# A change to a kernel

A Trainium2 kernel in raw Bass. Each change is traced through the code before it is run; then its result is given, and at the end why.

## The inputs

From the reference program:

~~~python
kernel_name = 'mk_adaln_d1_jaxref_r4_04c994'
~~~

The reference program's inputs, by name, type and shape:

~~~text
L0_attn_hidden_states: float32 [4, 512, 512]
L0_attn_Wq: float32 [512, 384]
L0_attn_Wk: float32 [512, 384]
L0_attn_Wv: float32 [512, 768]
L0_attn_Wa: float32 [512, 6]
L0_attn_Wb: float32 [512, 6]
L0_attn_Wg: float32 [512, 768]
L0_attn_Wo: float32 [768, 512]
L0_attn_conv_wq: float32 [384, 4]
L0_attn_conv_wk: float32 [384, 4]
L0_attn_conv_wv: float32 [768, 4]
L0_attn_A_log: float32 [6]
L0_attn_dt_bias: float32 [6]
L0_attn_norm_weight: float32 [128]
L0_ffn_w_gate: float32 [2048, 512]
L0_ffn_w_up: float32 [2048, 512]
L0_ffn_w_down: float32 [512, 2048]
L0_c: float32 [4, 512]
L0_wmod: float32 [512, 3072]
~~~

## The kernel

This version passes the check below. Parts that the changes do not touch are left out, as marked.

~~~python
import numpy as np
import concourse.bass as bass
from concourse import mybir
NB, SEQ, D, H, DK, DV, FF = 4, 512, 512, 6, 64, 128, 2048
NS = SEQ // 128
HEADS = [0, 2, 4, 1, 3, 5]
EPS = 1e-5
NT1 = 19
CONSTS = ["ident", "SG", "LE", "CH0", "CH1"]
def constants():
    i = np.arange(128)
    r, c = i[:, None], i[None, :]
# ... lines 13 to 30 left out
    later = (r64 > c64).astype(np.float32)
# ... lines 32 to 37 left out
def build(nc, x, W1, cw, dtb, alog, nw, Wo, cT, wmod, wg, cst, out):
# ... lines 39 to 41 left out
    def at(off, shape, dt=f32):
        names[0] += 1
        n = 4
        for s in shape[1:]:
            n *= s
        assert off % 32 == 0 and off + n <= 229216, (off, n)
        return nc.alloc_sbuf_tensor_at(f"t{names[0]}", shape, dt, offset=off)
# ... lines 49 to 51 left out
        def new(self, shape, dt=f32):
            n = 4
            for s in shape[1:]:
                n *= s
            t = at(self.p, shape, dt)
            self.p += (n + 31) // 32 * 32
            return t
    scrU = nc.dram_tensor("scrU", (16, 128, 15, 128), f32).ap()
    scrA = nc.dram_tensor("scrA", (NS, 96, 32, 32), f32).ap()
    scrP = nc.dram_tensor("scrP", (NS, 96, 32, 32), f32).ap()
    scrX = nc.dram_tensor("scrX", (NB, SEQ, D), f32).ap()
    scrN = nc.dram_tensor("scrN", (NB, SEQ, D), f32).ap()
    M = Map(16384)
    NC_ = len(CONSTS) * 128
    NX = NC_ + 512 + 256 + 192
    cs = M.new([128, NX + 8])
    C = {n: cs[:, i * 128:(i + 1) * 128] for i, n in enumerate(CONSTS)}
    sel = cs[0:4, NC_:NC_ + 512]
    selp = cs[0:4, NC_ + 512:NC_ + 768]
    within, later, above = (cs[:, NC_ + k:NC_ + k + 64] for k in (768, 832, 896))
    epsc, onec, halves = cs[:, NX:NX + 1], cs[:, NX + 1:NX + 2], cs[:, NX + 2:NX + 4]
    ident = C["ident"]
    cwt = M.new([128, 12, 4])
    nwt = M.new([128, 1])
    dtbt, nexpA = M.new([128, H]), M.new([128, H])
    modT = M.new([128, 4, 4, NB])
# ... lines 78 to 84 stand in the diff
    st6 = M.new([128, 2, 6])
    kT = M.new([128, 3, 2, 8, 128])
    P = M.new([128, NS, 24, 128])
    top = M.p
    A_ = Map(top)
# ... lines 90 to 93 left out
    Wlo = [A_.new([128, 4, 128], f32r) for _ in range(2)]
    Y = [A_.new([128, SEQ]) for _ in range(2)]
    O = [A_.new([128, SEQ]) for _ in range(3)]
# ... lines 97 to 120 stand in the diff
    Wearly = [at(e_off + i * 2048, [128, 4, 128], f32r) for i in range(4)]
# ... lines 122 to 125 left out
    B_ = Map(top)
    S = B_.new([128, NB * 3, 128])
# ... lines 128 to 133 left out
    PAT = [B_.new([128, H, 128]) for _ in range(2)]
# ... lines 135 to 179 left out
    PSt = nc.alloc_psum_tensor("ps", [128, 8, 512], f32)
    def bank(i):
        return PSt[:, i, :]
# ... lines 183 to 190 left out
    def sem(name):
        if name not in sems:
            sems[name] = nc.alloc_semaphore(name)
        return sems[name]
    def at_least(tok):
        return sem(tok[0]), tok[1]
    plan, count = [], {}
    def step(kind, **f):
        f["kind"] = kind
        plan.append(f)
        return f
    def tick(name, by=1):
        count[name] = count.get(name, 0) + by
        return name, count[name]
# ... lines 205 to 211 stand in the diff
    low_done = []
# ... lines 213 to 234 left out
    def release(i, tok):
        bank_free[i] = tok
# ... lines 237 to 247 left out
    next(nrm)
# ... lines 249 to 257 stand in the diff
    while 0 not in low_done:
# ... lines 259 to 284 left out
    wh.update(n=1, ring=2, free={0: last_k, 1: last_k})
    pairs = {"n": 0, "free": [("a_mod", 16), ("a_mod", 16)]}
    def take():
        p = pairs["n"] % 2
        pairs["n"] += 1
        return p, pairs["free"][p]
    def pfree(p, tok):
        pairs["free"][p] = tok
    def k_stage():
        p, free = take()
        step("gates", p=p, free=free)
        pfree(p, ("v_gates", 1))
        step("table", set="silu_and_others")
# ... lines 298 to 318 stand in the diff
            step("inv_gm", u=4 * s + w)
    def inverse_1(s):
        if s == 0:
            inv_gms(0)
            yield
        step("table", set="natural_log_exp_and_others")
        if s == 0:
            step("k2_log")
            p, free = take()
            step("sums", p=p, free=free)
            pfree(p, ("a_sums", 1))
        for w in range(4):
            u = 4 * s + w
            if w % 2 == 0:
                p, free = take()
            step("inv_exp", u=u, bank=4 + 2 * p + w % 2, free=free)
            if w % 2:
                pfree(p, ("a_iexp", u + 1))
        step("table", set="silu_and_others")
        if s < 3:
            inv_gms(s + 1)
        yield
        for w in range(4):
            u = 4 * s + w
            p, free = take()
            step("inv_kk", u=u, p=p, free=free)
# ... lines 345 to 360 stand in the diff
            if w:
                p, free = take()
                step("merge_b", u=4 * s + w - 1, p=p, free=free)
                pfree(p, tick("v_mg", 2))
            if w < 4:
                p, free = take()
# ... lines 367 to 378 stand in the diff
            return False
        return len(lane[0]) < 5 or made[lane[0][3]] >= lane[0][4]
    def begin(now):
        for l, lane in enumerate(lanes):
# ... lines 383 to 385 left out
    def side(l, n=99):
        while running[l] and left[l] and n:
            left[l] -= 1
            n -= 1
            if next(running[l][2], "end") == "end":
                running[l] = None
                if due(lanes[l], slot):
                    running[l] = lanes[l].pop(0)
                    left[l] += 1
# ... lines 395 to 404 left out
    for n, tile in enumerate(tile_seq):
        for b in range(4):
# ... lines 407 to 427 left out
            else:
                y = ys["n"] % 2
                step("conv_in", j=3 + tile, bank=i, done=t, y=y, n=ys["n"], tap=tap)
# ... lines 431 to 437 stand in the diff
                a = tick("a_cout")
                ys["n"] += 1
            tail_of(o, a, tile, b)
# ... lines 441 to 453 stand in the diff
    step("phase_b")
# ... lines 455 to 470 left out
        p, free = take()
        step(kind, u=u, p=p, free=free)
# ... lines 473 to 639 left out
    def unit(u):
        return u // 4, u % 4
# ... lines 642 to 647 stand in the diff
    def kbatch(b):
# ... lines 649 to 678 left out
    def sync(e):
# ... lines 680 to 684 left out
        def load_mod(r):
            i = MODS[r]
            if r >= 2:
                e.wait_ge(sem("mod_mm"), r - 1)
# ... lines 689 to 693 left out
        for st in plan:
# ... lines 695 to 698 left out
                e.dma_start(cs[:, 0:128], cst[:, 0:128]).then_inc(sem("d_id"), 16)
                e.dma_start(cs[:, NX:NX + 8], cst[:, NX:NX + 8]).then_inc(sem("d_id"), 16)
# ... lines 701 to 731 left out
            elif kind == "inv2_load":
# ... lines 733 to 741 stand in the diff
                xx, lane = st["x"], st["lane"]
# ... lines 743 to 755 stand in the diff
# ... lines 756 to 843 left out
    def tensor(e):
        def mm(o, l, r_, start, stop):
            return e.matmul(o, l, r_, start=start, stop=stop, skip_group_check=True)
        def mm3(o, lh, ll, rh, rl, first, stop):
            mm(o, lh, rh, first, False)
            mm(o, ll, rh, False, False)
            return mm(o, lh, rl, False, stop)
        def tr(o, i, idn):
# ... lines 852 to 875 stand in the diff
                if n == 0:
                    e.wait_ge(sem("d_id"), 32)
# ... lines 878 to 881 left out
                t.then_inc(sem("tr"), 1)
# ... lines 883 to 888 left out
                    e.wait_ge(sem("p_lo"), 4 * b + k + 1)
# ... lines 890 to 892 left out
            elif kind == "gates":
                e.wait_ge(sem("v_ab"), 4)
                e.wait_ge(*at_least(st["free"]))
                for u in range(16):
                    p, c = place(u)
                    t = tr(bank(4 + 2 * st["p"])[:, u * 12:u * 12 + 12],
# ... lines 899 to 910 stand in the diff
# ... lines 911 to 913 left out
                e.wait_ge(sem("v_g"), 1)
# ... lines 915 to 917 left out
            elif kind == "inv_exp":
                u = st["u"]
# ... lines 920 to 931 stand in the diff
                e.wait_ge(sem("a_ksi"), 4)
# ... lines 933 to 938 left out
                t.then_inc(sem("kk"), 1)
            elif kind == "merge_a":
# ... lines 941 to 947 stand in the diff
                        q = slice(64 * c + 32, 64 * c + 64)
                        t = mm(PSt[64 * c:64 * c + 32, 4 + 2 * p + c, h_ * 32:h_ * 32 + 32], Am[q, s, w * 6 + h_, :],
                               P[q, s, w * 6 + h_, q], True, True)
                t.then_inc(sem("merge_a"), 1)
            elif kind == "merge_b":
# ... lines 953 to 955 left out
                e.wait_ge(sem("v_tp"), 2 * u + 2)
# ... lines 957 to 963 stand in the diff
                e.wait_ge(sem("v_gn"), 10)
                if st["free"]:
                    e.wait_ge(*at_least(st["free"]))
                mm(bank(st["bank"]), selp[:, b * 128:(b + 1) * 128], gnat[:, 0, :], True, True).then_inc(sem("grow"), 1)
            elif kind == "gate_row":
# ... lines 969 to 971 left out
                mm(bank(st["bank"]), sel[:, b * 128:(b + 1) * 128], gnat[:, 1, :], True, True).then_inc(sem("grow"), 1)
# ... lines 973 to 1018 left out
            elif kind == "rec_x":
                u = st["u"]
                pp = place(u)[0]
                e.wait_ge(sem("v_prep"), u + 1)
# ... lines 1023 to 1029 stand in the diff
                            q = slice(64 * par, 64 * par + 64)
                            t = mm(PSt[64 * half:64 * half + 64, par, m * 128:m * 128 + 128],
# ... lines 1032 to 1132 left out
    def scalar(e):
        def act(o, i, f, **kw):
            return e.activation(o, i, f, **kw)
# ... lines 1136 to 1146 left out
        for st in plan:
# ... lines 1148 to 1154 left out
            elif kind == "norm":
                n = st["n"]
                if n < 16:
                    if n == 0:
                        e.wait_ge(sem("d_id"), 32)
                    e.wait_ge(sem("v_aggr"), n + 1)
                    stat(order[n], n, "a_st")
            elif kind == "mod":
                b, k = st["b"], st["k"]
# ... lines 1164 to 1170 stand in the diff
                    bias=modT[:, 0, k, b:b + 1]).then_inc(sem("a_mod"), 1)
# ... lines 1172 to 1179 left out
            elif kind in ("conv", "conv_in"):
# ... lines 1181 to 1185 left out
                if kind == "conv":
# ... lines 1187 to 1193 stand in the diff
                    if st["n"] >= 2:
                        e.wait_ge(sem("a_cout"), st["n"] - 1)
                    else:
                        e.wait_ge(sem("v_tap"), 36)
                    act(Y[st["y"]][:, :], bank(st["bank"]), ACT.Copy, scale=cwt[:, j, 3:4]).then_inc(sem("a_conv"), 1)
# ... lines 1199 to 1201 left out
                e.wait_ge(sem("v_tap"), 3 * st["tap"])
# ... lines 1203 to 1220 left out
            elif kind == "k_silu":
                b = st["b"]
# ... lines 1223 to 1228 stand in the diff
                e.wait_ge(sem("a_k2"), 1)
                act(rk[:, :, :], z2[:, :, :], ACT.Exp, scale=-0.5).then_inc(sem("a_k2"), 1)
            elif kind == "inv_exp":
# ... lines 1232 to 1236 left out
                e.wait_ge(sem("inv_g"), u + 1)
# ... lines 1238 to 1243 left out
            elif kind == "inv_kk":
# ... lines 1245 to 1249 left out
                for c in range(2):
                    q = slice(64 * c + 32, 64 * c + 64)
                    act(Am[q, s, w * 6:w * 6 + 6, :], Ab[u % 2][q, :, 0:32], ACT.Copy).then_inc(sem("a_am"), 1)
# ... lines 1253 to 1263 stand in the diff
                    e.wait_ge(sem(f"d_scrU{o}"), count[f"d_scrU{o}"])
                e.wait_ge(sem("proj"), final["proj"])
                e.wait_ge(sem("merge_b"), final["merge_b"])
# ... lines 1267 to 1271 left out
                act(gaB[:, b, :], bank(st["bank"]), ACT.Copy).then_inc(sem("a_grow"), 1)
# ... lines 1273 to 1278 left out
                act(gbB[:, b, :], bank(st["bank"]), ACT.Copy).then_inc(sem("a_grow"), 1)
            elif kind == "split_wo":
                n = st["n"]
                w_, wh_ = Wot[:, 2 * n:2 * n + 2, :], Woh[:, 2 * n:2 * n + 2, :]
# ... lines 1283 to 1351 left out
            elif kind == "norm_c" and st["n"] >= 3 and st["n"] - 3 < st["total"]:
                i = st["first"] + st["n"] - 3
                u = order[i]
# ... lines 1355 to 1361 stand in the diff
                if i % 2:
# ... lines 1363 to 1377 left out
                act(SI[n % 2][:, :], bank(st["bank"]), ACT.Silu).then_inc(sem("a_si"), 1)
# ... lines 1379 to 1384 left out
    def vector(e):
        def tt(o, a, b, op):
            return e.tensor_tensor(o, a, b, op)
        def ts(o, a, s1, s2, o1, o2):
            if s2 is None:
                return e.tensor_scalar(o, a, s1, None, o1)
            return e.tensor_scalar(o, a, s1, s2, o1, o2)
        def stats(u, slot_, src, n, name):
            if n >= 2:
                e.wait_ge(sem(name + "aggr"), n - 1)
            e.bn_stats(st6[:, slot_, :], src).then_inc(sem(name + "bn"), 1)
# ... lines 1396 to 1398 left out
        for st in plan:
# ... lines 1400 to 1406 stand in the diff
                    i = n - 1
                    u = order[i]
                    e.wait_ge(sem("a_st"), 2 * i + 2)
                    if i >= 2:
                        e.wait_ge(sem("tr"), i - 1)
                    ts(XN[i % 2][:, :], X[i % 4][:, :], mv[:, u, 0:1], rs[:, u:u + 1], ALU.subtract,
                       ALU.mult).then_inc(sem("v_xn"), 1)
# ... lines 1414 to 1433 stand in the diff
                ts(gnat[:, n, :], gnat[:, n, :], 0.25, None, ALU.max, None).then_inc(sem("v_gn"), 1)
                ts(sgn[:, n, :], src, 0.0, 2.0, ALU.is_ge, ALU.mult).then_inc(sem("v_gn"), 1)
                e.wait_ge(sem("v_gn"), k + 3)
                ts(sgn[:, n, :], sgn[:, n, :], -1.0, None, ALU.add, None).then_inc(sem("v_gn"), 1)
                e.wait_ge(sem("v_gn"), k + 4)
                tt(gnat[:, n, :], gnat[:, n, :], sgn[:, n, :], ALU.mult).then_inc(sem("v_gn"), 1)
# ... lines 1440 to 1449 left out
            elif kind == "conv":
                j, b, tap_ = st["j"], st["b"], st["tap"]
                yy, p_ = Y[tap_ % 2], bank(st["bank"])
# ... lines 1453 to 1455 left out
                                           yy[:, d + 1:SEQ], ALU.mult, ALU.add).then_inc(sem("v_tap"), 1)
                    e.wait_ge(sem("v_tap"), 3 * tap_ + d)
                e.scalar_tensor_tensor(kT[:, j, b // 2, :, 64 * (b % 2):64 * (b % 2) + 64], chunks(p_),
                                       cwt[:, j, 3:4], chunks(yy[:, :]), ALU.mult, ALU.add).then_inc(sem("v_tap"), 1)
            elif kind == "conv_tap":
                j, tap_, d = st["j"], st["tap"], st["d"]
                yy, p_ = Y[st["y"]][:, :], bank(st["bank"])
# ... lines 1463 to 1465 left out
                    e.wait_ge(sem("v_tap"), 3 * tap_ + d)
                e.scalar_tensor_tensor(yy[:, d + 1:SEQ], p_[:, 0:SEQ - d - 1], cwt[:, j, 2 - d:3 - d],
# ... lines 1468 to 1474 stand in the diff
                e.wait_ge(sem("gt"), 1)
                e.tensor_copy(zt[:, :, :].rearrange("p u c -> p (u c)"),
                              bank(4 + 2 * st["p"])[:, 0:192]).then_inc(sem("v_gates"), 1)
                sh = [128, 16, H]
                e.wait_ge(sem("v_gates"), 1)
                e.wait_ge(sem("d_small"), 64)
                tt(zt[:, :, 0:6], zt[:, :, 0:6], bc(dtbt[:, :], 1, sh), ALU.add).then_inc(sem("v_z"), 1)
# ... lines 1482 to 1490 left out
                tt(g[:, :, :], z3[:, :, :], bc(nexpA[:, :], 1, sh), ALU.mult).then_inc(sem("v_g"), 1)
                e.wait_ge(sem("v_g"), 1)
                e.tensor_copy(ghi[:, :, :], g[:, :, :]).then_inc(sem("v_g"), 1)
                e.wait_ge(sem("v_g"), 2)
                tt(glo[:, :, :], g[:, :, :], ghi[:, :, :].bitcast(f32), ALU.subtract).then_inc(sem("v_g"), 1)
            elif kind == "k2_sum":
                e.wait_ge(sem("k2"), 16)
# ... lines 1498 to 1519 left out
            elif kind == "inv_kk":
                u, p = st["u"], st["p"]
                e.wait_ge(sem("kk"), u + 1)
# ... lines 1523 to 1528 left out
                e.scalar_tensor_tensor(Ab[u % 2][:, :, :].rearrange("p (a m) t -> p a (m t)", a=2),
                                       PSt[:, 4 + 2 * p:6 + 2 * p, 0:192], -1.0,
# ... lines 1531 to 1536 stand in the diff
                s, w = unit(u)
                e.wait_ge(sem("merge_b"), u + 1)
                for c in range(2):
                    q, w_ = slice(64 * c, 64 * c + 32), slice(64 * c + 32, 64 * c + 64)
                    e.tensor_copy(P[q, s, w * 6:w * 6 + 6, w_],
                                  PSt[q, 4 + 2 * p + c, 0:192].rearrange("p (h t) -> p h t", h=6)).then_inc(sem("v_mg"), 1)
            elif kind == "merge_a":
# ... lines 1544 to 1555 stand in the diff
                e.wait_ge(sem("proj"), final["proj"])
                e.wait_ge(sem("merge_b"), final["merge_b"])
# ... lines 1558 to 1579 left out
            elif kind == "pr_kq":
# ... lines 1581 to 1584 left out
                e.tensor_scalar(QN[:, u % 2, :].rearrange("p (a m) -> p m a", a=2),
                                bank(4 + 2 * p)[:, 192:198].rearrange("p (m a) -> p m a", a=2), 128.0 * EPS * DK, None,
                                ALU.mult).then_inc(sem("v_qn"), 1)
                e.wait_ge(sem("a_pexp"), u + 1)
# ... lines 1589 to 1595 stand in the diff
                           PSt[q, 4 + 2 * p:6 + 2 * p, 0:192].rearrange("p a (m t) -> p a m t", m=3),
                           heads(Eb[:, :, :])[q, :, :, :], ALU.mult)
# ... lines 1598 to 1670 left out
            elif kind == "norm_c":
# ... lines 1672 to 1679 left out
                if n >= 3 and n - 3 < st["total"] and n % 2:
                    i = st["first"] + n - 3
# ... lines 1682 to 1688 stand in the diff
# ... lines 1689 to 1703 left out
                tt(GF[:, :], bank(st["bank"]), SI[n % 2][:, :], ALU.mult).then_inc(sem("v_gf"), 1)
# ... lines 1705 to 1708 left out
            elif kind == "down":
# ... lines 1710 to 1715 left out
                    e.tensor_copy(ya(u), bank(st["bank"])).then_inc(sem("v_y"), 1)
                else:
                    e.wait_ge(sem("v_y"), 16 * (q - 1) + 4 * b + s + 1)
                    tt(ya(u), bank(st["bank"]), ya(u), ALU.add).then_inc(sem("v_y"), 1)
                if q == NG - 1:
                    k = 4 * b + s
                    e.wait_ge(sem("v_y"), 16 * q + k + 1)
                    tt(ya(u), ya(u), gbB[:, b, :], ALU.mult).then_inc(sem("v_yo"), 1)
                    if u == 15:
                        e.wait_ge(sem("v_yo"), 16)
# ... lines 1726 to 1748 stand in the diff
            if newest:
                e.wait_ge(*at_least(newest[0]))
        def signal(ins, name):
            done[name] = done.get(name, 0) + 1
            newest[:] = [(name, done[name])]
            ins.then_inc(sem(name), 1)
        for st in plan:
            kind = st["kind"]
            if kind == "mod":
                b, k = st["b"], st["k"]
# ... lines 1759 to 1818 stand in the diff
                e.wait_ge(sem("proj"), final["proj"])
                e.wait_ge(sem("merge_b"), final["merge_b"])
                e.wait_ge(sem("a_cout"), final["a_cout"])
# ... lines 1822 to 1832 stand in the diff
                in_order()
                signal(e.tensor_tensor(Wol[:, 2 * n:2 * n + 2, :], Wot[:, 2 * n:2 * n + 2, :],
                                Woh[:, 2 * n:2 * n + 2, :].bitcast(f32), ALU.subtract), "p_wo")
            elif kind == "pr_gm":
# ... lines 1837 to 1839 left out
                sh = [128, H, 64]
# ... lines 1841 to 1850 left out
            elif kind == "rec_x":
                u = st["u"]
                pp = place(u)[0]
# ... lines 1854 to 1860 stand in the diff
                in_order()
# ... lines 1862 to 1902 left out
    with nc.Block() as block:
        @block.sync
        def _(e):
# ... lines 1906 to 1958 left out
~~~

## The check

Each version is built for the chip and then run in the instruction-level simulator with its race detector on. The run must end, and the outputs must be finite and agree with the reference within bounds. A version can fail by a data race, a semaphore race, a deadlock, NaN or inf, wrong values, a read of memory that it has not written, or a refusal by the build. The simulator fills memory that was never written with NaN and refuses most reads of bytes that still belong to an earlier tile. The race detector takes semaphore waits and drains, with what follows from them, as order. Queue order serves between TensorE's matmuls and transposes, except in the row-tile case below; on another engine it does not order a compute instruction's write after an earlier compute instruction's read, whatever the distance. It also counts as data races, when nothing orders them, two engines on one PSUM bank and 32-partition quadrant, reads included; two matmuls from different row tiles of one tiling mode into one bank and quadrant; and two Pool instructions in which different Q7 cores both read or both write the same 16 partitions, the cores being counted from each operand's start partition. A wait on an engine's compute instruction covers its earlier compute instructions. Most reads of SBUF or PSUM bytes last written under another tensor's name are refused, padding included.

## Change 1, to the kernel above

~~~diff
--- before.py
+++ after.py
@@ -78,7 +78,7 @@
     gnat = M.new([4, 2, D])
     g, beta, br, rk, EGR, glo = (M.new([128, 16, H]) for _ in range(6))
     ghi, lbh, lbl = (M.new([128, 16, H], f32r) for _ in range(3))
-    LEr, SGr, IDr, ABr = (M.new([128, n], f32r) for n in (128, 128, 128, 64))
+    SGr, IDr, ABr = (M.new([128, n], f32r) for n in (128, 128, 64))
     EX = M.new([128, 4, 16, H])
     GC = M.new([128, 2, 16, 3])
     mv, rs = M.new([128, 16, 2]), M.new([128, 16])
@@ -97,24 +97,24 @@
     Am = A_.new([128, NS, 24, 32])
     EI = [A_.new([128, H, 64]) for _ in range(4)]
     Ab = [A_.new([128, H, 64]) for _ in range(2)]
-    EV, GMT = A_.new([128, H, 32]), A_.new([128, H, 32])
+    GMT = [A_.new([128, H, 32]) for _ in range(2)]
     k2_off = A_.p
-    K2 = [at(k2_off + i * 1536, [128, 3, 128]) for i in range(2)]
+    K2 = [at(k2_off + i * 1536, [128, 3, 128]) for i in range(4)]
     P_at = [top - (4 - i) * 12288 for i in range(4)]
     nAps = [at(P_at[1], [96, 2, 32, 32]), at(P_at[2], [96, 2, 32, 32])]
     Pps = [A_.new([96, 2, 32, 32]), at(P_at[3], [96, 2, 32, 32])]
     tmps = [at(P_at[1] + 8192, [96, 512]), at(P_at[2] + 8192, [96, 512])]
-    IG = [[at(P_at[0] + i * 3072 + k * 1536, [128, H, 64], f32r) for k in range(2)] for i in range(4)]
+    IG = [at(P_at[0] + i * 1536, [128, H, 64]) for i in range(8)]
     assert A_.p <= 229216, A_.p
     p_off = top - NS * 24 * 128 * 4
     S_ = Map(p_off)
-    wm = [S_.new([128, 4, 512]) for _ in range(2)]
-    modn = S_.new([4, 2, 512])
     X = [S_.new([128, D]) for _ in range(4)]
     XN = [S_.new([128, D]) for _ in range(2)]
+    wm, modn = [S_.new([128, 4, 512])], S_.new([4, 2, D])
+    wm.append(S_.new([128, 4, 512]))
+    sgn = S_.new([4, 2, D])
     HF = [S_.new([128, SEQ]) for _ in range(4)]
     cTt = S_.new([128, 4, 4])
-    sgn = S_.new([4, 2, D])
     assert S_.p <= top
     am_off = a_after_h + 11 * 2048
     e_off = am_off + 12288
@@ -205,7 +205,7 @@
     def bc(ap, axis, shape):
         return ap.unsqueeze(axis).broadcast_to(shape)
     order = [s * 4 + b for b in range(4) for s in range(4)]
-    tile_seq = [0, 9, 1, 10, 2, 11, 3, 12, 4, 13, 5, 14, 6, 7, 8]
+    tile_seq = [0, 1, 9, 2, 10, 11, 3, 12, 4, 13, 5, 6, 7, 8, 14]
     MODS = [0, 1, 3, 2, 4, 5]
     WSEQ = [0, 1, 2, 3] + [4 + n for n in tile_seq]
     step("setup")
@@ -249,9 +249,11 @@
     next(nrm)
     hw = [split_w(0), split_w(1)]
     for r in (0, 1):
-        step("mod_col", r=r, dst=r, bank=r)
-        release(r, tick("v_mod"))
+        step("mod_row", r=r, bank=r)
         step("load_mod", r=r + 2)
+    for r in (0, 1):
+        step("mod_turn", r=r, n=r, dst=r, bank=r)
+        release(r, tick("v_turn"))
     next(nrm)
     next(nrm)
     hw += [split_w(2), split_w(3)]
@@ -298,21 +300,27 @@
         for b in range(4):
             step("k_silu", b=b)
         yield
-        for r, dst in ((2, 2), (3, 0), (4, 3), (5, 1)):
-            p, free = take()
-            step("mod_row" if r % 2 else "mod_col", r=r, dst=dst, bank=4 + 2 * p, free=free)
-            pfree(p, tick("v_mod"))
-            if r < 4:
-                step("load_mod", r=r + 2)
-            yield
         p, free = take()
-        for u in range(16):
-            step("k2", u=u, p=p, free=free)
-            if u % 3 == 2:
+        for n in range(16):
+            step("k2", n=n, p=p, free=free)
+            if n % 8 == 7:
                 yield
         step("k2_sum", p=p)
         pfree(p, ("v_k2", 1))
-        yield
+    def late_mods():
+        for r in (2, 3, 4, 5):
+            p, free = take()
+            step("mod_row", r=r, bank=4 + 2 * p, free=free)
+            if r < 4:
+                step("load_mod", r=r + 2)
+            if r % 2:
+                step("mod_gate", r=r, n=r // 2 - 1)
+                pfree(p, ("v_mod", r + 1))
+            else:
+                yield
+                step("mod_turn", r=r, n=1 + r // 2, dst=1 + r // 2, bank=4 + 2 * p)
+                pfree(p, tick("v_turn"))
+            yield
     made = {"kk": 0, "v": 0, "p": 0}
     def inv_gms(s):
         for w in range(4):
@@ -345,16 +353,29 @@
             pfree(p, ("v_ab6", u + 1))
             made["kk"] = u + 1
             yield
-    def inverse_2(lane, x):
+    def inverse_2(lane, x, begin_after, end_after):
+        for _ in range(begin_after):
+            yield
         step("inv2_load", lane=lane, x=x)
-        for _ in range(8):
+        for _ in range(begin_after):
             yield
-        for j in range(31):
-            step("inv2_mul", lane=lane, x=x, j=j)
+        for i in range(31):
+            if lane == "p" and i == 20:
+                step("clear_p", s=0)
+            step("inv2_mul", lane=lane, x=x, i=i)
             yield
-            step("inv2_add", lane=lane, x=x, j=j)
+            step("inv2_add", lane=lane, x=x, i=i)
+            yield
+        for s_ in ((1,), (2, 3))[x]:
+            step("clear_p", s=s_)
+        for _ in range(end_after):
             yield
         step("inv2_store", lane=lane, x=x)
+        for _ in range(end_after):
+            yield
+        step("inv2_back", lane=lane, x=x)
+        for _ in range(end_after):
+            yield
         made[lane] = 1
     def merge(s):
         for w in range(5):
@@ -367,12 +388,13 @@
                 step("merge_a", u=4 * s + w, p=p, free=free)
                 pfree(p, tick("a_mg", 2))
             yield
-    lanes = [[(0, 1, k_stage()), (9, 1, inverse_1(0)), (14, 1, inverse_1(1)), (18, 1, inverse_1(2)),
-              (22, 1, inverse_1(3)), (0, 1, merge(0), "v", 1), (0, 1, merge(1)), (0, 1, merge(2), "p", 1),
-              (0, 1, merge(3))],
-             [(0, 3, inverse_2("v", 0), "kk", 8)],
-             [(0, 5, inverse_2("p", 1), "kk", 16)]]
-    running, left = [None] * 3, [0] * 3
+    lanes = [[(0, 2, k_stage()), (2, 2, inverse_1(0)), (4, 2, inverse_1(1)), (6, 2, inverse_1(2)),
+              (8, 2, inverse_1(3)), (0, 2, merge(0), "p", 1), (0, 2, merge(1)), (0, 2, merge(2), "v", 1),
+              (0, 2, merge(3))],
+             [(0, 5, inverse_2("v", 1, 2, 3), "kk", 16)],
+             [(0, 3, inverse_2("p", 0, 3, 3), "kk", 8)],
+             [(1, 1, late_mods())]]
+    running, left = [None] * 4, [0] * 4
     slot = 0
     def due(lane, now):
         if not lane or lane[0][0] > now:
@@ -431,7 +453,7 @@
                 tick("a_conv")
                 for k in range(3):
                     step("conv_tap", j=3 + tile, bank=i, y=y, tap=tap, d=k)
-                    side(1, 1)
+                left[1] = min(left[1], 1)
                 tap += 1
                 release(i, tick("v_tap", 3))
                 step("conv_out", y=y, o=o, tap=tap, free=o_free.get(o))
@@ -441,13 +463,12 @@
             if (n, b) == (14, 2):
                 p_end = count["proj"]
                 step("load_u", u=0)
-            side(0)
-            side(1)
-            side(2)
+            for l in (3, 0, 1, 2):
+                side(l)
             slot += 1
     while any(running) or any(lanes):
         begin(99)
-        for l in range(3):
+        for l in range(4):
             side(l)
     n_proj = count["proj"]
     step("table", set="natural_log_exp_and_others")
@@ -642,6 +663,10 @@
     def place(u):
         s, w = unit(u)
         return w // 2, 2 * s + w % 2
+    k2_order = [4 * s_ + 2 * p_ + c_ for p_ in range(2) for s_ in range(4) for c_ in range(2)]
+    def evict(u):
+        s, w = unit(u)
+        return Am[:, s, w * 6:w * 6 + 6, :]
     def kcols(u):
         p, c = place(u)
         return kT[:, :, p, c, :]
@@ -733,9 +758,8 @@
                 xx = st["x"]
                 e.wait_ge(sem("d_a0"), 256 * (xx + 1))
                 e.wait_ge(sem("d_a1"), 256 * (xx + 1))
-                e.wait_ge(sem("p_lo"), 16)
                 e.wait_ge(sem("v_gn"), 10)
-                e.wait_ge(sem("k2"), 16)
+                e.wait_ge(sem("v_turn"), 4)
                 for i in range(2):
                     e.dma_start(nAps[xx][:, i, :, :], scrA[2 * xx + i]).then_inc(sem(f"d_nap{xx}"), 16)
             elif kind == "inv2_store":
@@ -743,13 +767,15 @@
                 e.wait_ge(sem(lane + "_i2a"), 31)
                 for i in range(2):
                     e.dma_start(scrP[2 * xx + i], Pps[xx][:, i, :, :]).then_inc(sem(f"d_pp{xx}"), 16)
+            elif kind == "inv2_back":
+                xx = st["x"]
                 e.wait_ge(sem(f"d_pp{xx}"), 32)
                 for s in (2 * xx, 2 * xx + 1):
                     e.wait_ge(sem("p_pz"), s + 1)
                     for k in range(4):
                         q = slice(32 * k, 32 * k + 32)
                         e.dma_start(P[q, s, :, q],
-                                    scrP[s, k * 24:k * 24 + 24].rearrange("h c t -> c h t")).then_inc(sem(f"d_pin{s}"), 16)
+                                    scrP[s, k * 24:k * 24 + 24].rearrange("h c t -> c h t")).then_inc(sem(f"d_pin{xx}"), 16)
             elif kind == "load_u":
                 u = st["u"]
                 p, c = place(u)
@@ -852,24 +878,23 @@
             return e.transpose(o, i, idn)
         for st in plan:
             kind = st["kind"]
-            if kind == "mod_col":
+            if kind == "mod_row":
                 r = st["r"]
                 e.wait_ge(sem(f"d_wm{r % 2}"), 16 * (r // 2 + 1))
                 e.wait_ge(sem("a_set"), 1)
                 if r >= 2:
                     e.wait_ge(*at_least(st["free"]))
-                for c in range(4):
-                    for k in range(4):
-                        t = mm(bank(st["bank"])[:, 4 * c:4 * c + 4], wm[r % 2][:, k, c * 128:c * 128 + 128], cTt[:, k, :],
-                               c == 0 and k == 0, k == 3)
-                t.then_inc(sem("mod_mm"), 1)
-            elif kind == "mod_row":
-                r = st["r"]
-                e.wait_ge(sem(f"d_wm{r % 2}"), 16 * (r // 2 + 1))
-                e.wait_ge(*at_least(st["free"]))
                 for k in range(4):
                     t = mm(bank(st["bank"])[0:4, :], cTt[:, k, :], wm[r % 2][:, k, :], k == 0, k == 3)
                 t.then_inc(sem("mod_mm"), 1)
+            elif kind == "mod_turn":
+                r = st["r"]
+                if r == 0:
+                    e.wait_ge(sem("d_id"), 32)
+                e.wait_ge(sem("v_mod"), r + 1)
+                for k in range(4):
+                    t = tr(bank(st["bank"])[:, 4 * k:4 * k + 4], modn[:, r % 2, k * 128:k * 128 + 128], ident[0:4, 0:4])
+                t.then_inc(sem("turn"), 1)
             elif kind == "norm" and st["n"] >= 2:
                 n = st["n"] - 2
                 e.wait_ge(sem("v_xn"), n + 1)
@@ -899,12 +924,13 @@
                            ab[:, (8 * p + c) * 128:(8 * p + c) * 128 + 128], ident[0:12, 0:12])
                 t.then_inc(sem("gt"), 1)
             elif kind == "k2":
-                u = st["u"]
-                if u == 0:
+                n = st["n"]
+                u = k2_order[n]
+                if n == 0:
                     e.wait_ge(*at_least(st["free"]))
-                e.wait_ge(sem("p_k2"), u + 1)
+                e.wait_ge(sem("a_k2sq" if n % 2 else "p_k2sq"), n // 2 + 1)
                 for m in range(3):
-                    t = mm(bank(4 + 2 * st["p"])[:, u * 6 + 2 * m:u * 6 + 2 * m + 2], K2[u % 2][:, m, :], halves, True, True)
+                    t = mm(bank(4 + 2 * st["p"])[:, u * 6 + 2 * m:u * 6 + 2 * m + 2], K2[n % 4][:, m, :], halves, True, True)
                 t.then_inc(sem("k2"), 1)
             elif kind == "sums":
                 bk = bank(4 + 2 * st["p"])
@@ -920,12 +946,11 @@
                 o = bank(st["bank"])[:, 0:384]
                 e.wait_ge(*at_least(st["free"]))
                 e.wait_ge(sem("v_lb"), 3)
-                e.wait_ge(sem("v_cr"), 4)
-                e.wait_ge(sem("p_ig"), 2 * u + 2)
+                e.wait_ge(sem("v_cr"), 3)
+                e.wait_ge(sem("p_ig"), u + 1)
                 mm(o, IDr[:, :], bc(lbh[:, u, :], 2, [128, H, 64]), True, False)
                 mm(o, IDr[:, :], bc(lbl[:, u, :], 2, [128, H, 64]), False, False)
-                mm(o, LEr[:, :], IG[u % 4][0][:, :, :], False, False)
-                mm(o, LEr[:, :], IG[u % 4][1][:, :, :], False, True).then_inc(sem("inv_g"), 1)
+                mm(o, C["LE"], IG[u % 8][:, :, :], False, True).then_inc(sem("inv_g"), 1)
             elif kind == "inv_kk":
                 u, p = st["u"], st["p"]
                 e.wait_ge(*at_least(st["free"]))
@@ -941,7 +966,7 @@
                 u, p = st["u"], st["p"]
                 s, w = unit(u)
                 e.wait_ge(*at_least(st["free"]))
-                e.wait_ge(sem(f"d_pin{s}"), 64)
+                e.wait_ge(sem(f"d_pin{s // 2}"), 128)
                 e.wait_ge(sem("a_am"), 2 * u + 2)
                 for h_ in range(6):
                     for c in range(2):
@@ -957,7 +982,7 @@
                 for h_ in range(6):
                     for c in range(2):
                         q = slice(64 * c, 64 * c + 32)
-                        t = mm(PSt[q, 4 + 2 * p + c, h_ * 32:h_ * 32 + 32], GMT[q, h_, :], EV[q, h_, :], True, True)
+                        t = mm(PSt[q, 4 + 2 * p + c, h_ * 32:h_ * 32 + 32], GMT[u % 2][q, h_, :], evict(u)[q, h_, :], True, True)
                 t.then_inc(sem("merge_b"), 1)
             elif kind == "gate_pair":
                 b = st["b"]
@@ -1023,7 +1048,7 @@
                 if before(u):
                     e.wait_ge(sem("v_s"), before(u))
                 else:
-                    e.wait_ge(sem("p_zero"), 1)
+                    e.wait_ge(sem("p_fill"), 3)
                 for m in range(3):
                     for half in range(2):
                         for par in range(2):
@@ -1164,7 +1189,7 @@
                 i = 4 * b + k
                 e.wait_ge(sem("tr"), 4 * b + 4)
                 if i == 0:
-                    e.wait_ge(sem("v_mod"), 2)
+                    e.wait_ge(sem("v_turn"), 2)
                 if i >= 4:
                     e.wait_ge(sem("p_lo"), i - 3)
                 act(HF[k][:, :], bank(4 + k), ACT.Identity, scale=modT[:, 1, k, b:b + 1],
@@ -1187,7 +1212,7 @@
                     if tap_ >= 2:
                         e.wait_ge(sem("v_tap"), 3 * tap_ - 3)
                     else:
-                        e.wait_ge(sem("v_y0"), 2)
+                        e.wait_ge(sem("v_fill"), 2)
                     act(Y[tap_ % 2][:, 1:SEQ], bank(st["bank"])[:, 0:SEQ - 1], ACT.Copy,
                         scale=cwt[:, j, 2:3]).then_inc(sem("a_conv"), 1)
                 else:
@@ -1223,6 +1248,11 @@
                 kk_ = kbatch(b)
                 e.wait_ge(sem("v_tap"), 9 * (b + 1))
                 act(kk_, kk_, ACT.Silu).then_inc(sem("a_ksi"), 1)
+            elif kind == "k2" and st["n"] % 2:
+                n = st["n"]
+                if n >= 4:
+                    e.wait_ge(sem("k2"), n - 3)
+                act(K2[n % 4][:, :, :], kcols(k2_order[n]), ACT.Square).then_inc(sem("a_k2sq"), 1)
             elif kind == "k2_log":
                 e.wait_ge(sem("v_k2"), 1)
                 act(z2[:, :, :], kq2[:, :, :], ACT.Ln).then_inc(sem("a_k2"), 1)
@@ -1253,11 +1283,9 @@
             elif kind == "merge_a":
                 u, p = st["u"], st["p"]
                 e.wait_ge(sem("merge_a"), u + 1)
-                if u:
-                    e.wait_ge(sem("merge_b"), u)
                 for c in range(2):
                     q = slice(64 * c, 64 * c + 32)
-                    act(EV[q, :, :], PSt[q, 4 + 2 * p + c, 0:192].rearrange("p (h t) -> p h t", h=6),
+                    act(evict(u)[q, :, :], PSt[q, 4 + 2 * p + c, 0:192].rearrange("p (h t) -> p h t", h=6),
                         ACT.Copy).then_inc(sem("a_mg"), 1)
             elif kind == "phase_b":
                 for o in range(3):
@@ -1355,7 +1383,7 @@
                 hf = HF0[i % 2] if i < 4 else HFC[i % 2]
                 c = (u // 4) * 128
                 if i == 0:
-                    e.wait_ge(sem("v_mod"), 6)
+                    e.wait_ge(sem("v_turn"), 4)
                     e.wait_ge(sem("rec_o"), 16)
                     e.wait_ge(sem("v_s"), 16)
                     e.wait_ge(sem("v_prep"), 16)
@@ -1400,7 +1428,7 @@
             kind = st["kind"]
             if kind == "setup":
                 for k in range(2):
-                    e.memset(Y[k][:, 0:1], 0.0).then_inc(sem("v_y0"), 1)
+                    e.memset(Y[k][:, 0:1], 0.0).then_inc(sem("v_fill"), 1)
             elif kind == "norm":
                 n = st["n"]
                 if 1 <= n < 17:
@@ -1414,20 +1442,26 @@
                 if n < 16:
                     e.wait_ge(sem(f"d_x{n % 4}"), 16 * (n // 4 + 1))
                     stats(order[n], n % 2, X[n % 4][:, :], n, "v_")
-            elif kind == "mod_col":
+            elif kind == "mod_row":
                 r = st["r"]
                 e.wait_ge(sem("mod_mm"), r + 1)
+                if r >= 2:
+                    if r == 5:
+                        e.wait_ge(sem("v_gn"), 5)
+                    else:
+                        e.wait_ge(sem("turn"), r - 1)
+                e.tensor_copy(modn[:, r % 2, :], bank(st["bank"])[0:4, :]).then_inc(sem("v_mod"), 1)
+            elif kind == "mod_turn":
+                e.wait_ge(sem("turn"), st["n"] + 1)
                 dst = modT[:, st["dst"], :, :].rearrange("p k b -> p (k b)")
                 if st["dst"] % 2:
-                    ts(dst, bank(st["bank"])[:, 0:16], 1.0, None, ALU.add, None).then_inc(sem("v_mod"), 1)
+                    ts(dst, bank(st["bank"])[:, 0:16], 1.0, None, ALU.add, None).then_inc(sem("v_turn"), 1)
                 else:
-                    e.tensor_copy(dst, bank(st["bank"])[:, 0:16]).then_inc(sem("v_mod"), 1)
-            elif kind == "mod_row":
-                r, n = st["r"], st["dst"]
-                src = modn[:, n, :]
+                    e.tensor_copy(dst, bank(st["bank"])[:, 0:16]).then_inc(sem("v_turn"), 1)
+            elif kind == "mod_gate":
+                r, n = st["r"], st["n"]
+                src = modn[:, r % 2, :]
                 k = 5 * n
-                e.wait_ge(sem("mod_mm"), r + 1)
-                e.tensor_copy(src, bank(st["bank"])[0:4, :]).then_inc(sem("v_mod"), 1)
                 e.wait_ge(sem("v_mod"), r + 1)
                 e.scalar_tensor_tensor(gnat[:, n, :], src, -1.0, src, ALU.mult, ALU.max).then_inc(sem("v_gn"), 1)
                 e.wait_ge(sem("v_gn"), k + 1)
@@ -1468,7 +1502,6 @@
                                        yy[:, d + 1:SEQ], ALU.mult, ALU.add).then_inc(sem("v_tap"), 1)
             elif kind == "gates":
                 e.wait_ge(sem("d_cst"), 16)
-                e.tensor_copy(LEr[:, :], C["LE"]).then_inc(sem("v_cr"), 1)
                 e.tensor_copy(SGr[:, :], C["SG"]).then_inc(sem("v_cr"), 1)
                 e.tensor_copy(IDr[:, :], ident).then_inc(sem("v_cr"), 1)
                 e.tensor_copy(ABr[:, :], above).then_inc(sem("v_cr"), 1)
@@ -1531,6 +1564,12 @@
                                        EI[u % 4][:, :, :].rearrange("p (a m) t -> p a (m t)", a=2), ALU.mult,
                                        ALU.mult).then_inc(sem("v_ab6"), 1)
             elif kind in ("inv2_mul", "inv2_add") and st["lane"] == "v":
+                if st["kind"] == "inv2_mul" and st["i"] == 0:
+                    e.wait_ge(sem("p_lo"), 16)
+                    e.memset(Pps[1][:, :, :, :], 0.0).then_inc(sem("v_fill"), 1)
+                    e.wait_ge(sem("v_fill"), 3)
+                    e.memset(diagonal(1), 1.0).then_inc(sem("v_fill"), 1)
+                    e.wait_ge(sem("v_fill"), 4)
                 substitute(e, st).then_inc(sem("v_i2m" if kind == "inv2_mul" else "v_i2a"), 1)
             elif kind == "merge_b":
                 u, p = st["u"], st["p"]
@@ -1544,12 +1583,12 @@
                 u = st["u"]
                 s, w = unit(u)
                 if w == 0:
-                    e.wait_ge(sem(f"d_pin{s}"), 64)
-                if u:
-                    e.wait_ge(sem("merge_b"), u)
+                    e.wait_ge(sem(f"d_pin{s // 2}"), 128)
+                if u >= 2:
+                    e.wait_ge(sem("merge_b"), u - 1)
                 for c in range(2):
                     q = slice(64 * c, 64 * c + 32)
-                    e.transpose(GMT[q, :, :], P[q, s, w * 6:w * 6 + 6, q]).then_inc(sem("v_tp"), 1)
+                    e.transpose(GMT[u % 2][q, :, :], P[q, s, w * 6:w * 6 + 6, q]).then_inc(sem("v_tp"), 1)
             elif kind == "phase_b":
                 for o in range(3):
                     e.wait_ge(sem(f"d_scrU{o}"), count[f"d_scrU{o}"])
@@ -1589,7 +1628,7 @@
                 if u >= 2:
                     e.wait_ge(sem("rec_o"), u - 1)
                 else:
-                    e.wait_ge(sem("p_zero"), 3)
+                    e.wait_ge(sem("p_fill"), 5)
                 for half in range(2):
                     q = slice(64 * half, 64 * half + 64)
                     t = tt(heads(PAT[u % 2][:, :, :])[q, :, :, q],
@@ -1682,7 +1721,7 @@
                     u = order[i]
                     hf = HF0[i % 2] if i < 4 else HFC[i % 2]
                     if i == 0:
-                        e.wait_ge(sem("v_mod"), 6)
+                        e.wait_ge(sem("v_turn"), 4)
                         e.wait_ge(sem("rec_o"), 16)
                         e.wait_ge(sem("v_s"), 16)
                     elif i == 2:
@@ -1726,23 +1765,24 @@
                         e.wait_ge(sem("out_x"), 15)
                         e.wait_ge(sem(f"d_xc{k % 4}"), 16 * (k // 4 + 1) + (80 if k % 4 < 2 else 0))
                         tt(ya(u), ya(u), XC[k % 4][:, :], ALU.add).then_inc(sem("out_x"), 1)
+    def diagonal(x):
+        return Pps[x][:, :, :, :].rearrange("p i a b -> p i (a b)")[:, :, 0:1024:33]
     def substitute(e, st):
-        xx, lane, j = st["x"], st["lane"], st["j"]
-        n, w_ = j + 1, 31 - j
+        xx, lane, i = st["x"], st["lane"], st["i"]
+        j = 31 - i
+        w_ = 32 - j
         Pp, nA = Pps[xx], nAps[xx]
-        t_ = tmps[xx][:, 0:2 * n * w_].rearrange("p (i c t) -> p i c t", i=2, c=n)
-        sh = [96, 2, n, w_]
+        t_ = tmps[xx][:, 0:2 * j * w_].rearrange("p (i c t) -> p i c t", i=2, c=j)
+        sh = [96, 2, j, w_]
         if st["kind"] == "inv2_mul":
-            if j == 0:
-                e.wait_ge(sem(f"p_pp{xx}"), 2)
+            if i == 0:
                 e.wait_ge(sem(f"d_nap{xx}"), 32)
             else:
-                e.wait_ge(sem(lane + "_i2a"), j)
-            return e.tensor_tensor(t_, Pp[:, :, 0:n, j:j + 1].broadcast_to(sh), bc(nA[:, :, j + 1:32, j], 2, sh),
-                                   ALU.mult)
+                e.wait_ge(sem(lane + "_i2a"), i)
+            return e.tensor_tensor(t_, bc(Pp[:, :, j, j:32], 2, sh), bc(nA[:, :, j, 0:j], 3, sh), ALU.mult)
         else:
-            e.wait_ge(sem(lane + "_i2m"), j + 1)
-            return e.tensor_tensor(Pp[:, :, 0:n, j + 1:32], Pp[:, :, 0:n, j + 1:32], t_, ALU.add)
+            e.wait_ge(sem(lane + "_i2m"), i + 1)
+            return e.tensor_tensor(Pp[:, :, 0:j, j:32], Pp[:, :, 0:j, j:32], t_, ALU.add)
     def gpsimd(e):
         done, newest = {}, []
         def in_order():
@@ -1759,60 +1799,45 @@
                 e.wait_ge(sem("a_hi"), 4 * b + k + 1)
                 in_order()
                 signal(e.tensor_tensor(Hlo[:, b, k, :], HF[k][:, :], Hhi[:, b, k, :].bitcast(f32), ALU.subtract), "p_lo")
-            elif kind == "k2":
-                u = st["u"]
+            elif kind == "k2" and st["n"] % 2 == 0:
+                n = st["n"]
+                u = k2_order[n]
                 e.wait_ge(sem("a_ksi"), 2 * place(u)[0] + 2)
-                if u >= 2:
-                    e.wait_ge(sem("k2"), u - 1)
+                if n >= 4:
+                    e.wait_ge(sem("k2"), n - 3)
                 in_order()
-                signal(e.tensor_tensor(K2[u % 2][:, :, :], kcols(u), kcols(u), ALU.mult), "p_k2")
+                signal(e.tensor_tensor(K2[n % 4][:, :, :], kcols(u), kcols(u), ALU.mult), "p_k2sq")
             elif kind == "inv_gm":
                 u = st["u"]
                 if u == 0:
-                    e.wait_ge(sem("v_g"), 3)
-                    e.wait_ge(sem("v_mod"), 6)
+                    e.wait_ge(sem("v_g"), 1)
+                    e.wait_ge(sem("tr"), 16)
                     e.wait_ge(sem("d_cst"), 16)
-                if u >= 4:
-                    e.wait_ge(sem("inv_g"), u - 3)
+                if u >= 8:
+                    e.wait_ge(sem("inv_g"), u - 7)
                 sh = [128, H, 64]
                 in_order()
-                signal(e.tensor_tensor(IG[u % 4][0][:, :, :], bc(later, 1, sh), bc(ghi[:, u, :].bitcast(f32), 2, sh),
-                                       ALU.mult), "p_ig")
+                signal(e.tensor_tensor(IG[u % 8][:, :, :], bc(later, 1, sh), bc(g[:, u, :], 2, sh), ALU.mult), "p_ig")
+            elif kind == "inv2_load" and st["x"] == 0:
+                e.wait_ge(sem("k2"), 16)
                 in_order()
-                signal(e.tensor_tensor(IG[u % 4][1][:, :, :], bc(later, 1, sh), bc(glo[:, u, :], 2, sh), ALU.mult),
-                       "p_ig")
-            elif kind == "inv2_load":
-                xx = st["x"]
-                e.wait_ge(sem("v_gn"), 10)
-                e.wait_ge(sem("k2"), 16)
-                if xx == 0:
-                    e.wait_ge(sem("inv_g"), 8)
-                else:
+                signal(e.memset(Pps[0][:, :, :, :], 0.0), "p_fill")
+                in_order()
+                signal(e.memset(diagonal(0), 1.0), "p_fill")
+                in_order()
+            elif kind == "clear_p":
+                s = st["s"]
+                if s == 0:
                     e.wait_ge(sem("inv_g"), 16)
-                    in_order()
-                    signal(e.memset(P[:, 0, :, :], 0.0), "p_pz")
+                elif s >= 2:
+                    e.wait_ge(sem("v_i2a"), 31)
+                if s == 3:
+                    e.wait_ge(sem("d_pp1"), 32)
                 in_order()
-                signal(e.memset(Pps[xx][:, :, :, :], 0.0), f"p_pp{xx}")
-                in_order()
-                signal(e.memset(Pps[xx][:, :, :, :].rearrange("p i a b -> p i (a b)")[:, :, 0:1024:33], 1.0),
-                       f"p_pp{xx}")
-            elif kind == "inv2_store":
-                if st["x"] == 0:
-                    e.wait_ge(sem("v_i2a"), 31)
-                    in_order()
-                    signal(e.memset(P[:, 1, :, :], 0.0), "p_pz")
-                else:
-                    e.wait_ge(sem("d_pp1"), 32)
-                    for s in (2, 3):
-                        in_order()
-                        signal(e.memset(P[:, s, :, :], 0.0), "p_pz")
+                signal(e.memset(P[:, s, :, :], 0.0), "p_pz")
             elif kind in ("inv2_mul", "inv2_add") and st["lane"] == "p":
                 in_order()
                 signal(substitute(e, st), "p_i2m" if kind == "inv2_mul" else "p_i2a")
-            elif kind == "inv2_store" and st["s"] == 2:
-                e.wait_ge(sem("d_pp1"), 32)
-                in_order()
-                signal(e.memset(P[:, 3, :, :], 0.0), "p_pz")
             elif kind == "phase_b":
                 for o in range(3):
                     e.wait_ge(sem(f"d_scrU{o}"), count[f"d_scrU{o}"])
@@ -1822,11 +1847,11 @@
                 e.wait_ge(sem("a_mg"), final["a_mg"])
                 e.wait_ge(sem("v_mg"), final["v_mg"])
                 in_order()
-                signal(e.memset(S[:, :, :], 0.0), "p_zero")
+                signal(e.memset(S[:, :, :], 0.0), "p_fill")
                 in_order()
-                signal(e.memset(PAT[0][:, :, :], 0.0), "p_zero")
+                signal(e.memset(PAT[0][:, :, :], 0.0), "p_fill")
                 in_order()
-                signal(e.memset(PAT[1][:, :, :], 0.0), "p_zero")
+                signal(e.memset(PAT[1][:, :, :], 0.0), "p_fill")
             elif kind == "split_wo":
                 n = st["n"]
                 e.wait_ge(sem("a_wo"), 2 * n + 2)
@@ -1854,7 +1879,7 @@
                 if before(u):
                     e.wait_ge(sem("v_s"), before(u))
                 else:
-                    e.wait_ge(sem("p_zero"), 1)
+                    e.wait_ge(sem("p_fill"), 3)
                 if u:
                     e.wait_ge(sem("v_s"), u)
                 e.wait_ge(sem("v_ex"), 1)
~~~

### Trace

1. Hunks in order.
 - LEr goes (512 bytes).
 - EV goes; GMT is doubled; K2 gets four slots; IG becomes eight f32 tiles; X, XN, wm, modn and sgn are re-laid over P.
 - tile_seq is reordered.
 - mod_col becomes mod_row plus mod_turn (semaphores `v_mod`, `turn`, `v_turn`).
 - k2 is reordered and shared between Pool and ScalarE.
 - late_mods becomes a lane of its own and uses `take()`.
 - The substitution runs backwards, with clear_p, store and back steps (`p_pz`, `d_pin`).
 - New lanes and rates; EV moves into Am; fills are renamed `p_fill`/`v_fill`; waits are retargeted.

2. Layout. One P slice is 24*128*4 = 12288 bytes.
 - X 8192 + XN 4096 fill slice 0, as do eight IG tiles of 1536.
 - wm[0] 8192 + modn 4096 fill slice 1; nAps[0] lies over wm[0] and tmps[0] over modn.
 - wm[1] and sgn fill slice 2, under nAps[1] and tmps[1].
 - HF fills 8192 of slice 3, under Pps[1]; cTt lies after it.
 - K2 takes 6144 bytes inside Pps[0]'s 8192.
 EV+GMT was 1536 bytes and GMT[2] is 1536, so that part of the map does not grow.

3. Are the overlays ordered? Pool's IG write waits `tr` 16, and PE reached that only after `v_xn` 16. `inv2_load` waits `v_gn` 10 and `v_turn` 4, so every reader of wm, modn and sgn is finished. Pps[1]'s memset waits `p_lo` 16, and Pps[0]'s waits `k2` 16. These close.

4. Substitution. For i=0, j=31 and w_=1: P[c,31] += P[31,31]*nA[31,c] for c<31. For i=15, j=16 and the tile is 2*16*16 = 512 floats, exactly tmps. For i=30, j=1. Row j is final when it is used, because every larger j came first. Algebraically this is X = I + XN, the same inverse. Vector's i=0 waits `v_fill` 4 before it reads Pps[1].

5. inv_exp: `mm(o, C["LE"], IG[u % 8]...)` takes two fp32 operands. `v_cr` 3 follows Vector's `d_cst` wait, so LE has landed. IG reuse at u=8 waits `inv_g` 1, which matches.

6. EV in Am: ScalarE writes partitions 64c..64c+31, while inv_kk's copies fill 64c+32..64c+63. Each u has its own six columns. GMT[u%2] at u=2 waits `merge_b` 1, which is u=0's reader. These agree.

7. modn reuse: r=2 waits `turn` 1, r=3 waits 2, r=4 waits 3, r=5 waits `v_gn` 5. Turn numbers are 0,1,2,3 for r=0,1,2,4, and dst is 0,1,2,3. The counts match.

8. Lane timing, with `begin` (its inner lines are left out) read as giving each running lane its rate per slot.
 - Lane 0 at rate 2: slot 0 runs gates/silu and k2 0-7; slot 1 runs k2 8-15 and the end; slot 2 runs inverse_1(0)'s inv_gms and exps; slot 3 runs kk 0 and 1; slot 4 runs kk 2 and 3.
 - kk reaches 8 in slot 7 and 16 in slot 12, so lane p starts at 8 and lane v at 13.
 - Lane p's call 68 is its last add and call 69 clears slice 1, both in slot 30.
 - Lane v makes 3 + 40 + 4 + 20 = 67 calls by the end of slot 31, and call 67 is its clear of 2 and 3.
 `p_pz` therefore counts slices 0,1,2,3 in order. Pool's wait on `d_pp1` for slice 3 does not close a cycle with lane p's store, which needs only adds already ahead of it.

9. Late lane at rate 1 from slot 1: slot 1 mod_row r=2; slot 2 its turn; slot 3 r=3 with its gate; slot 4 mod_row r=4; slot 5 its turn; slot 6 r=5. Between row and turn it yields while still holding pair p, and `pfree` comes only after the turn. Can lane 0 take that pair meanwhile? `take()` simply alternates, returning `pairs["n"] % 2` and whatever token is stored.

10. Takes numbered:
 - gates 0 (p0); k2 1 (p1); r=2 2 (p0).
 - Slot 2: the turn frees p0 with `v_turn` 3; sums 3 (p1); exps 4 (p0) and 5 (p1).
 - Slot 3, side order `(3, 0, 1, 2)`: r=3 6 (p0), freed as `v_mod` 4; kk0 7 (p1), freed as `v_ab6` 1; kk1 8 (p0), freed as `v_ab6` 2.
 - Slot 4: r=4 9 (p1), not freed; kk2 10 (p0); kk3 11 (p1).
 r=2's hold was safe, since slot 1's lane 0 makes no take. r=4's hold is crossed: kk3 gets p1 with the stale token `v_ab6` 1.

11. Consequence. r=4 uses bank 4+2*1 = 6, partitions 0-3; inv_kk u=3 uses banks 6 and 7. PE's order is mod_row r=4, kk2 (`v_ab6` 2), kk3 (`v_ab6` 1, `a_ksi` 4). Vector's order is kk1, the copy `modn[:, r % 2, :], bank(st["bank"])[0:4, :]` for r=4, kk2, kk3. Both `v_ab6` tokens come from Vector work before that copy, so nothing printed holds kk3's write of bank 6 behind Vector's read of bank 6. Lines 933-938, kk's matmul loop, are left out.

12. Second crossing: mod_turn r=4 waits only `v_mod` 5, which Vector signals before its kk3 step. PE's transposes into bank 6, columns 0-15, are then unordered with Vector's kk3 read `PSt[:, 4 + 2 * p:6 + 2 * p, 0:192]`. Could slot 5's projections order it? They wait on tokens of other banks released earlier; the printed lines show none for `v_ab6` 4. The Trainium skill's PSUM page says two engines on one bank and quadrant at once raise a collision and are not arbitrated, so disjoint columns would not help either.

13. Does another reading of the rate rescue it? Any two kk takes between r=4's row and turn return the same parity, and rate 2 with kk as the current stage gives two.

14. Weighing: overlays, counts and the substitution hold. The pair held across a yield by late_mods is crossed on the built plan itself, and bank 6 is then touched by PE and Vector with no order. Values could also go wrong, but the detector should meet the unordered access first. The forecast is a data race on a PSUM bank.

Verdict before the run: it fails with a data race (chance of passing: 8 in 100).

### Result

The version failed with a data race.

~~~text
RaceCondition: Single-core race (core 0)
READ(t25_73) without proper synchronization with prior op WRITE(t25_73) which is Activation instruction #90, but this READ is only synchronized with Activation instructions through #87.
Prior Instruction I-10980 : ACT Activation wait:S[v_tap]>=9 out=[dt.float32@t25_73_set:[[6144, 128], [2048, 3], [128, 8], [1, 64]]] in=[dt.float32@t25_73_set:[[6144, 128], [2048, 3], [128, 8], [1, 64]], 0, 1, 0] func=ActivationFunctionType.Silu  update:S[a_ksi]++1
Current Instruction I-10987 : ACT Activation out=[dt.float32@t50_98_set:[[384, 128], [1, 384]]] in=[dt.float32@t25_73_set+128:[[6144, 128], [2048, 3], [1, 128]], 0, 1, 0] func=ActivationFunctionType.Square  update:S[a_k2sq]++1
~~~

## Trying a fix

The message names two Activation instructions: I-10980, the Silu in place on batch 0 of `kT` (#90, `a_ksi`), and I-10987, the Square that reads `kT` at +128, synchronized only through #87. That offset is `kcols(1)`, so n=1. Pool's half of `k2` waits `a_ksi` 2 * place(u)[0] + 2; the added ScalarE half waits only `k2`, from n=4. Queue order does not make the Silu visible. A repair can supply that same wait, for both batches of the chunk pair. Steps 10 to 12 found a second slip, hidden by this stop: `late_mods` keeps its pair over a yield while `take()` hands it out again. The row should free its pair at `v_mod` and the turn should take its own, keeping the yield.

~~~diff
--- before.py
+++ after.py
@@ -314,10 +314,11 @@
             if r < 4:
                 step("load_mod", r=r + 2)
+            pfree(p, ("v_mod", r + 1))
             if r % 2:
                 step("mod_gate", r=r, n=r // 2 - 1)
-                pfree(p, ("v_mod", r + 1))
             else:
                 yield
-                step("mod_turn", r=r, n=1 + r // 2, dst=1 + r // 2, bank=4 + 2 * p)
+                p, free = take()
+                step("mod_turn", r=r, n=1 + r // 2, dst=1 + r // 2, bank=4 + 2 * p, free=free)
                 pfree(p, tick("v_turn"))
             yield
@@ -892,4 +893,6 @@
                 if r == 0:
                     e.wait_ge(sem("d_id"), 32)
+                if r >= 2:
+                    e.wait_ge(*at_least(st["free"]))
                 e.wait_ge(sem("v_mod"), r + 1)
                 for k in range(4):
@@ -1251,4 +1254,5 @@
             elif kind == "k2" and st["n"] % 2:
                 n = st["n"]
+                e.wait_ge(sem("a_ksi"), 2 * place(k2_order[n])[0] + 2)
                 if n >= 4:
                     e.wait_ge(sem("k2"), n - 3)
~~~

All four Silus precede the Squares in ScalarE's queue, so waiting for `a_ksi` 2 or 4 cannot block. Each late row frees its pair after Vector's copy, and each turn waits for its own pair, so no kk step can share bank 6 unordered. The two extra takes shift parity for later steps, which carry their own tokens. The pair of `k2` is still held over yields, safe if it ends in slot 1. Left-out waits remain the main risk. Chance of passing: 77 in 100.

The patched version passed the check.

The run confirms that the patched version passes, though it was not run on a chip. The `a_ksi` wait cures the reported fault. The pair hunks were not tested alone, so the crossing at bank 6 is not proven by a run. Freeing at the row and taking at the turn keeps the yield. The forecast's "shift parity for later steps" is loose: after the second extra take the shift is two, so the parity returns. That `k2` ends in slot 1 rests on the left-out `begin`.

## Why change 1 failed

The deciding rule is the check's own: on ScalarE, queue order is not order for data, so a read of an earlier instruction's output needs a semaphore wait or a drain. Before the change every square ran on Pool behind `e.wait_ge(sem("a_ksi"), 2 * place(u)[0] + 2)`; the change kept that wait for Pool's half only.

The rule for the second slip: `take()` only alternates, and a stored token protects a pair only if it stands for the pair's last use. A pair must not be held over a yield in which the other lanes can take twice.

Harm on a chip is unclear for the Squares. The Trainium skill's VectorE page measures stale same-engine reads on VectorE and for a ScalarE accumulator output used as the next scale. Here the Silus for b = 2 and 3 lie between the needed writes and the read, a distance that those measurements do not cover for ScalarE.

The trace in hindsight. The outcome was forecast rightly by a cause other than the reported one: steps 10 to 12 blame a PSUM bank, while the run stopped at `kT` in SBUF. Step 1 noted k2 "shared between Pool and ScalarE", yet no later step listed the Square's waits.

Step 14 is false in "the detector should meet the unordered access first": the access it means is the one on bank 6, and the detector met the Square's read first. Step 13 is false in "Any two kk takes between r=4's row and turn return the same parity": takes alternate, so by step 10 kk2 gets p0 and kk3 gets p1, and only the second of the two meets r=4's pair. Recounts of takes 0 to 11, `v_ab6` 1 and 2, and 3 + 40 + 4 + 20 = 67 agree.

The crossing of pair 1 by kk3 was not tested: no run reported it, and the patched version removes it together with the reported race. Steps 8 to 13 rest on the left-out `begin`, step 11 also on left-out matmul lines.

To carry over. When part of a Pool loop is moved to ScalarE, carry its waits along, including the wait on ScalarE's own earlier write of the data unless another wait or a drain already covers that write, because the check does not count queue order there as completion.
